# Attention state update moved from GpSimd, through the SBUF copy, to VectorE straight from PSUM; ScalarE's copy of the output sums narrowed to match

A Trainium2 kernel in raw Bass, reviewed for correctness before it was run.

## The reference

~~~python
import numpy as np
import jax
import jax.numpy as jnp
def _softmax(x, axis=-1):
    return jax.nn.softmax(x, axis=axis)
def _gelu(x):
    return jax.nn.gelu(x, approximate=True)
def _silu(x):
    return jax.nn.silu(x)
def _sigmoid(x):
    return jax.nn.sigmoid(x)
def _layernorm(x, axis=-1, eps=1e-05):
    m = jnp.mean(x, axis=axis, keepdims=True)
    v = jnp.var(x, axis=axis, keepdims=True)
    return (x - m) / jnp.sqrt(v + eps)
def _scatter_add(tgt, idx, src, axis=0):
    return tgt.at[idx].add(src)
def _segment_sum(src, seg, n):
    return jax.ops.segment_sum(src, seg, n)
kernel_name = 'mk_seq_preln_d1_jaxref_r8_a9350a'
def setup_inputs(seed: int=0):
    np.random.seed(seed)
    _w = jnp.asarray
    def _L0_attn_setup():
        import math
        import jax, jax.numpy as jnp
        import numpy as np
        NHEAD = 16
        HEAD_DIM = 64
        D_MODEL = 128
        B, T = (2, 512)
        def _cosformer(x, Wq, bq, Wk, bk, Wv, bv, Wo, bo):
            Bsz, Tlen, _ = x.shape
            H, dh = (NHEAD, HEAD_DIM)
            Q = (x @ Wq + bq).reshape(Bsz, Tlen, H, dh)
            K = (x @ Wk + bk).reshape(Bsz, Tlen, H, dh)
            V = (x @ Wv + bv).reshape(Bsz, Tlen, H, dh)
            Qp = jax.nn.relu(Q)
            Kp = jax.nn.relu(K)
            angles = math.pi / (2.0 * Tlen) * jnp.arange(Tlen, dtype=jnp.float32)
            cosw = jnp.cos(angles)[None, :, None, None]
            sinw = jnp.sin(angles)[None, :, None, None]
            Qc, Qs = (Qp * cosw, Qp * sinw)
            Kc, Ks = (Kp * cosw, Kp * sinw)
            tm = lambda a: jnp.moveaxis(a, 1, 0)
            Qc, Qs, Kc, Ks, Vt = (tm(Qc), tm(Qs), tm(Kc), tm(Ks), tm(V))
            S0 = jnp.zeros((Bsz, H, dh, dh), dtype=x.dtype)
            z0 = jnp.zeros((Bsz, H, dh), dtype=x.dtype)
            def step(carry, inp):
                S_cos, S_sin, z_cos, z_sin = carry
                qc, qs, kc, ks_, v = inp
                S_cos = S_cos + kc[..., :, None] * v[..., None, :]
                S_sin = S_sin + ks_[..., :, None] * v[..., None, :]
                z_cos = z_cos + kc
                z_sin = z_sin + ks_
                num = jnp.einsum('bhi,bhij->bhj', qc, S_cos) + jnp.einsum('bhi,bhij->bhj', qs, S_sin)
                den = jnp.sum(qc * z_cos + qs * z_sin, axis=-1)
                den = jnp.maximum(den, 1e-06)[..., None]
                return ((S_cos, S_sin, z_cos, z_sin), num / den)
            _, out = jax.lax.scan(step, (S0, S0, z0, z0), (Qc, Qs, Kc, Ks, Vt))
            out = jnp.moveaxis(out, 0, 1).reshape(Bsz, Tlen, H * dh)
            return out @ Wo + bo
        key = jax.random.key(seed)
        ks = jax.random.split(key, 9)
        HD = NHEAD * HEAD_DIM
        s_in = 1.0 / math.sqrt(D_MODEL)
        s_out = 1.0 / math.sqrt(HD)
        return {'x': jax.random.normal(ks[0], (B, T, D_MODEL), dtype=jnp.float32), 'Wq': jax.random.normal(ks[1], (D_MODEL, HD), dtype=jnp.float32) * s_in, 'bq': jnp.zeros((HD,), dtype=jnp.float32), 'Wk': jax.random.normal(ks[2], (D_MODEL, HD), dtype=jnp.float32) * s_in, 'bk': jnp.zeros((HD,), dtype=jnp.float32), 'Wv': jax.random.normal(ks[3], (D_MODEL, HD), dtype=jnp.float32) * s_in, 'bv': jnp.zeros((HD,), dtype=jnp.float32), 'Wo': jax.random.normal(ks[4], (HD, D_MODEL), dtype=jnp.float32) * s_out, 'bo': jnp.zeros((D_MODEL,), dtype=jnp.float32)}
    _L0_attn_in = _L0_attn_setup()
    def _L0_ffn_setup():
        import jax, jax.numpy as jnp
        import numpy as np
        B, S, D, E, F, TOP_K = (4, 256, 128, 8, 512, 2)
        key = jax.random.key(seed)
        k0, k1, k2, k3 = jax.random.split(key, 4)
        init = lambda k, shape, fan: (jax.random.normal(k, shape, jnp.float32) / np.sqrt(fan)).astype(jnp.float32)
        return {'x': jax.random.normal(k0, (B, S, D), jnp.float32), 'gate_w': init(k1, (D, E), D), 'w1': init(k2, (E, D, F), D), 'b1': jnp.zeros((E, F), jnp.float32), 'w2': init(k3, (E, F, D), F), 'b2': jnp.zeros((E, D), jnp.float32)}
    _L0_ffn_in = _L0_ffn_setup()
    _d = {'L0_attn_x': _L0_attn_in['x'], 'L0_attn_Wq': _L0_attn_in['Wq'], 'L0_attn_bq': _L0_attn_in['bq'], 'L0_attn_Wk': _L0_attn_in['Wk'], 'L0_attn_bk': _L0_attn_in['bk'], 'L0_attn_Wv': _L0_attn_in['Wv'], 'L0_attn_bv': _L0_attn_in['bv'], 'L0_attn_Wo': _L0_attn_in['Wo'], 'L0_attn_bo': _L0_attn_in['bo'], 'L0_ffn_gate_w': _L0_ffn_in['gate_w'], 'L0_ffn_w1': _L0_ffn_in['w1'], 'L0_ffn_b1': _L0_ffn_in['b1'], 'L0_ffn_w2': _L0_ffn_in['w2'], 'L0_ffn_b2': _L0_ffn_in['b2']}
    _x0 = _d['L0_attn_x']
    _d['L0_attn_x'] = jax.random.normal(jax.random.fold_in(jax.random.key(seed), 1), (1, 2048, 128), dtype=_x0.dtype)
    del _x0
    return _d
def reference(L0_attn_x, L0_attn_Wq, L0_attn_bq, L0_attn_Wk, L0_attn_bk, L0_attn_Wv, L0_attn_bv, L0_attn_Wo, L0_attn_bo, L0_ffn_gate_w, L0_ffn_w1, L0_ffn_b1, L0_ffn_w2, L0_ffn_b2):
    def _L0_attn_ref(x, Wq, bq, Wk, bk, Wv, bv, Wo, bo):
        import math
        import jax, jax.numpy as jnp
        import numpy as np
        NHEAD = 16
        HEAD_DIM = 64
        D_MODEL = 128
        B, T = (2, 512)
        def _cosformer(x, Wq, bq, Wk, bk, Wv, bv, Wo, bo):
            Bsz, Tlen, _ = x.shape
            H, dh = (NHEAD, HEAD_DIM)
            Q = (x @ Wq + bq).reshape(Bsz, Tlen, H, dh)
            K = (x @ Wk + bk).reshape(Bsz, Tlen, H, dh)
            V = (x @ Wv + bv).reshape(Bsz, Tlen, H, dh)
            Qp = jax.nn.relu(Q)
            Kp = jax.nn.relu(K)
            angles = math.pi / (2.0 * Tlen) * jnp.arange(Tlen, dtype=jnp.float32)
            cosw = jnp.cos(angles)[None, :, None, None]
            sinw = jnp.sin(angles)[None, :, None, None]
            Qc, Qs = (Qp * cosw, Qp * sinw)
            Kc, Ks = (Kp * cosw, Kp * sinw)
            tm = lambda a: jnp.moveaxis(a, 1, 0)
            Qc, Qs, Kc, Ks, Vt = (tm(Qc), tm(Qs), tm(Kc), tm(Ks), tm(V))
            S0 = jnp.zeros((Bsz, H, dh, dh), dtype=x.dtype)
            z0 = jnp.zeros((Bsz, H, dh), dtype=x.dtype)
            def step(carry, inp):
                S_cos, S_sin, z_cos, z_sin = carry
                qc, qs, kc, ks_, v = inp
                S_cos = S_cos + kc[..., :, None] * v[..., None, :]
                S_sin = S_sin + ks_[..., :, None] * v[..., None, :]
                z_cos = z_cos + kc
                z_sin = z_sin + ks_
                num = jnp.einsum('bhi,bhij->bhj', qc, S_cos) + jnp.einsum('bhi,bhij->bhj', qs, S_sin)
                den = jnp.sum(qc * z_cos + qs * z_sin, axis=-1)
                den = jnp.maximum(den, 1e-06)[..., None]
                return ((S_cos, S_sin, z_cos, z_sin), num / den)
            _, out = jax.lax.scan(step, (S0, S0, z0, z0), (Qc, Qs, Kc, Ks, Vt))
            out = jnp.moveaxis(out, 0, 1).reshape(Bsz, Tlen, H * dh)
            return out @ Wo + bo
        return _cosformer(x, Wq, bq, Wk, bk, Wv, bv, Wo, bo)
    def _L0_ffn_ref(x, gate_w, w1, b1, w2, b2):
        import jax, jax.numpy as jnp
        import numpy as np
        B, S, D, E, F, TOP_K = (4, 256, 128, 8, 512, 2)
        b, s, d = x.shape
        e = gate_w.shape[1]
        xf = x.reshape(-1, d)
        t = xf.shape[0]
        logits = xf @ gate_w
        top_w, top_idx = jax.lax.top_k(logits, TOP_K)
        top_w = jax.nn.softmax(top_w.astype(jnp.float32), axis=-1).astype(x.dtype)
        combine = jnp.zeros((t, e), x.dtype).at[jnp.arange(t)[:, None], top_idx].add(top_w)
        h = jax.nn.gelu(jnp.einsum('td,edf->tef', xf, w1) + b1, approximate=False)
        y = jnp.einsum('tef,efd->ted', h, w2) + b2
        out = jnp.einsum('ted,te->td', y, combine)
        return out.reshape(b, s, d)
    x = L0_attn_x
    x = x + _L0_attn_ref(_layernorm(x, axis=-1), L0_attn_Wq, L0_attn_bq, L0_attn_Wk, L0_attn_bk, L0_attn_Wv, L0_attn_bv, L0_attn_Wo, L0_attn_bo)
    x = x + _L0_ffn_ref(_layernorm(x, axis=-1), L0_ffn_gate_w, L0_ffn_w1, L0_ffn_b1, L0_ffn_w2, L0_ffn_b2)
    return x
_drawn_inputs = setup_inputs
def setup_inputs(seed=0):
    import zlib
    import numpy as np
    out = dict(_drawn_inputs(seed))
    spreads = {'L0_attn_bq': (0.0, 0.836),
     'L0_attn_bk': (0.0, 1.089),
     'L0_attn_bv': (0.0, 0.1),
     'L0_attn_bo': (0.0, 0.1),
     'L0_ffn_b1': (0.0, 0.1),
     'L0_ffn_b2': (0.0, 0.1)}
    factors = {}
    for name, (base, spread) in spreads.items():
        noise = np.random.default_rng([zlib.crc32(name.encode()), seed]).standard_normal(out[name].shape)
        drawn = base * np.exp(spread * noise) if base else spread * noise
        out[name] = jnp.asarray(drawn.astype(out[name].dtype))
    for name, factor in factors.items():
        out[name] = (out[name] * factor).astype(out[name].dtype)
    return out
~~~

## The kernel before

This version passed the check below.

Parts that the change does not touch are left out, as marked.

~~~python
import math
from contextlib import ExitStack
import numpy as np
import concourse.bass as bass
from concourse import mybir
ALU = mybir.AluOpType
ACT = mybir.ActivationFunctionType
F32 = mybir.dt.float32
F32R = mybir.dt.float32r
U32 = mybir.dt.uint32
P = 128
T, D = 2048, 128
H, DH = 16, 64
HD = H * DH
E, F = 8, 512
EPS = 1e-5
DEN_MIN = 1e-6
NC = T // P
SC = 4
NS = NC // SC
ST = SC * P
NP = H // 2
VW = DH + 1
CS = 2 * VW
GH = 4
NG = H // GH
FB = F // P
EJ = 2
QK_JOBS = 2 * NP
V_JOBS = 2 * SC
K_JOBS = 2 * SC
GROUPS = SC * NG
PH = 2 * GH
PAIRS = GROUPS // 2
V_AT = {2 * _m + 2: _m for _m in range(V_JOBS - 1)}
K_AT = {NP + 1 + _m: _m for _m in range(K_JOBS - 1)}
OT_AT, WO_AT, YT_AT, GATE_AT = 3, 5, 11, 14
STATS_AFTER, NORM_AFTER, NORMED_AFTER, YLOW_AFTER, BEST_AFTER = 1, 2, 3, 5, 6
STEPS = EJ * NS
AHEAD = 4
def step(n):
    return n % STEPS // NS, n % NS
def moe_block(nc, x, Wq, bq, Wk, bk, Wv, bv, Wo, bo, gate_w, w1, b1, w2, b2,
              c_rot, c_pair, c_ident, c_iota, out, rows):
    with ExitStack() as ctx:
        def sb(name, shape, dt=F32):
            return ctx.enter_context(nc.sbuf_tensor(name, shape, dt))
        def sem(name):
            return ctx.enter_context(nc.semaphore(name))
        ps = ctx.enter_context(nc.psum_tensor("ps", [P, 8, 512], F32))
# ... lines 51 to 75 left out
        am = sb("am", [P, 2, 2, PH // 2, P])
        state = sb("state", [P, NP, CS])
        tcs = sb("tcs", [P, 2, H, VW])
        rden = sb("rden", [P, 2, H])
        dmax = sb("dmax", [P, 2, H])
# ... lines 81 to 109 left out
        def sb_attn(name, shape):
            return attn.enter_context(nc.sbuf_tensor(name, shape, F32))
# ... lines 112 to 114 left out
        w_in = [kn[:, k, :] for k in (3, 1, 2)]
        os = sb_attn("os", [P, 2, 2, 2 * CS])
        vb = os[:].rearrange("p a r n -> p (a r n)")[:, 0:HD].rearrange("p (a n) -> p a n", a=2)
        vcs = sb_attn("vcs", [P, SC, H, 2, VW])
        attn.close()
# ... lines 120 to 163 left out
        am_ok = sem("am_ok")
        o_ps = sem("o_ps")
        os_ok = sem("os_ok")
        tcs_ok = sem("tcs_ok")
        st_ok = sem("st_ok")
        dmax_ok = sem("dmax_ok")
        rden_ok = sem("rden_ok")
# ... lines 171 to 220 left out
        def _(sp):
# ... lines 222 to 227 left out
            sp.dma_start(bv_all[:], bv.rearrange("(a n) -> a n", a=1).broadcast_to([P, HD])).then_inc(row_in, 16)
            sp.dma_start(gate_sb[:], gate_w).then_inc(row_in, 16)
            sp.dma_start(w_in[0], Wq).then_inc(wl_in[0], 16)
            for c in range(SC):
                sp.dma_start(pair[:, c, :], c_pair[:, c, :]).then_inc(pair_in[c], 16)
            sp.dma_start(bo_all[:], bo.rearrange("(a n) -> a n", a=1).broadcast_to([P, D])).then_inc(c_in, 16)
            for k in range(1, NS):
                sp.dma_start(x_sb[:, k * SC:(k + 1) * SC, :], xv[:, k * SC:(k + 1) * SC, :]).then_inc(x_in[k], 16)
            sp.dma_start(b2_sb[:], b2).then_inc(c_in, 16)
            sp.dma_start(iota[:], c_iota).then_inc(c_in, 16)
            sp.dma_start(wo_sb[:], Wo.rearrange("(b p) n -> p b n", p=P)).then_inc(c_in, 16)
            for j in range(EJ):
                sp.dma_start(w1_in[:, j, :], w1[j]).then_inc(w1_load[j], 16)
            def first_w2():
                sp.wait_ge(o_ps, NS * GROUPS)
                sp.wait_ge(st_ok, NS * GROUPS)
                for j in range(EJ):
                    sp.dma_start(w2_in[:, j, :, :], w2[j].rearrange("(b p) d -> p b d", p=P)).then_inc(w2_load[j], 16)
            with sp.Fori(1, NS) as i:
                for c in range(SC):
                    sp.wait_ge(am_ok, i * PAIRS - PAIRS + (c + 1) * 2)
                    sp.dma_start(pair[:, c, :], c_pair[:, bass.ds(i * SC + c, 1), :].rearrange("p a t -> p (a t)")
                                 ).then_inc(pair_in[c], 16)
                sp.wait_ge(cT_ok, i)
                sp.dma_start(rows[:, bass.ds(i * ST - ST, ST)], combT[:].rearrange("e c p -> e (c p)")
                             ).then_inc(comb_out, 16)
            first_w2()
            sp.wait_ge(cT_ok, NS)
            sp.dma_start(rows[:, (NS - 1) * ST:], combT[:].rearrange("e c p -> e (c p)")).then_inc(comb_out, 16)
            sp.wait_ge(comb_out, 16 * NS)
            for j in range(EJ):
                sp.dma_start(comb_row[:, j, (NS - 1) * ST:], rows[j:j + 1, (NS - 1) * ST:].broadcast_to([P, ST])
                             ).then_inc(comb_load[j], 16)
            with sp.Fori(1, E // EJ) as i:
                for j in range(EJ):
                    sp.wait_ge(w1hi_ok, i * EJ + (j + 1 - EJ))
                    sp.wait_ge(w1lo_ok, i * EJ + (j + 1 - EJ))
                    sp.dma_start(w1_in[:, j, :], w1[bass.ds(i * EJ + j, 1), :, :].rearrange("e d f -> d (e f)")
                                 ).then_inc(w1_load[j], 16)
                    sp.wait_ge(w2hi_ok, i * EJ + (j + 1 - EJ))
                    sp.wait_ge(w2lo_ok, i * EJ + (j + 1 - EJ))
                    sp.dma_start(w2_in[:, j, :, :], w2[bass.ds(i * EJ + j, 1), :, :].rearrange("e (b p) d -> p (e b) d", p=P)
                                 ).then_inc(w2_load[j], 16)
                for j in range(EJ):
                    sp.wait_ge(part_ok, i * STEPS + (j + 1 - EJ) * NS)
                    sp.dma_start(comb_row[:, j, :], rows[bass.ds(i * EJ + j, 1), :].broadcast_to([P, T])
                                 ).then_inc(comb_load[j], 16)
            ov = out.rearrange("a (c p) d -> p (a c) d", p=P)
            for k in range(NS):
                sp.wait_ge(out_ok, k + 1)
                sp.dma_start(ov[:, k * SC:(k + 1) * SC, :], acc[:, k * SC:(k + 1) * SC, :]).then_inc(stored, 16)
            sp.wait_ge(stored, 16 * NS)
        @block.gpsimd
        def _(pool):
            pool.memset(neg_half[:], -0.5).then_inc(memsets, 1)
            pool.memset(state[:], 0.0).then_inc(memsets, 1)
            pool.memset(x_sb[:, NC:, :], 0.0).then_inc(memsets, 1)
            pool.memset(mv[:, NC:, :], 0.0).then_inc(memsets, 1)
            pool.memset(rstd[:, NC:], 0.0).then_inc(memsets, 1)
            pool.wait_ge(memsets, 5)
            for k in range(NS):
                pool.wait_ge(var1, k + 1)
                pool.tensor_tensor(rstd[:, k * SC:(k + 1) * SC], veps[:, k * SC:(k + 1) * SC],
                                   neg_half[:, 0:SC], ALU.pow).then_inc(rstd1_ok, 1)
            def normalise(i, c):
                pool.wait_ge(rden_ok, i * SC + c + 1)
                if c >= 2:
                    pool.wait_ge(oT_ps, i * 2 * SC + 2 * (c - 1))
                pool.tensor_tensor(on[:, c % 2, :, :], tcs[:, c % 2, :, 0:DH],
                                   rden[:, c % 2, :, None].broadcast_to([P, H, DH]), ALU.mult
                                   ).then_inc(on_ok, 1)
            def tail(i):
                pool.wait_ge(var2, i + 1)
                pool.tensor_tensor(rstd2[:], veps2[:], neg_half[:, 0:SC], ALU.pow).then_inc(rstd2_ok, 1)
                pool.wait_ge(yThi_ok, i + 1)
                pool.tensor_copy(yTall[:, 0, bass.ds(i * ST, ST)], f32(yT_hi[:])).then_inc(yT_all, 1)
                pool.wait_ge(yTlo_ok, i + 1)
                pool.tensor_copy(yTall[:, 1, bass.ds(i * ST, ST)], f32(yT_lo[:])).then_inc(yT_all, 1)
            def carry(i, n):
                g = n % NG
                pool.wait_ge(os_ok, i * GROUPS + n + 1)
                pool.tensor_tensor(state[:, 2 * g:2 * g + 2, :], state[:, 2 * g:2 * g + 2, :],
                                   os[:, n % 2, :, CS:], ALU.add).then_inc(st_ok, 1)
            for c in range(SC):
                for n in range(c * NG, (c + 1) * NG):
                    carry(0, n)
                normalise(0, c)
            with pool.Fori(1, NS) as i:
                tail(i - 1)
                for c in range(SC):
                    for n in range(c * NG, (c + 1) * NG):
                        carry(i, n)
                    if c < 2:
                        pool.wait_ge(oT_ps, (i - 1) * 2 * SC + 2 * (c + SC - 1))
                    normalise(i, c)
            pool.wait_ge(st_ok, NS * GROUPS)
            pool.memset(accT[:], 0.0).then_inc(accT_zero, 1)
            pool.wait_ge(comb_out, 16 * (NS - 1))
            pool.wait_ge(v_rot, NS * V_JOBS)
            for j in range(EJ):
                pool.dma_start(comb_row[:, j, 0:(NS - 1) * ST], rows[j:j + 1, 0:(NS - 1) * ST]
                               .broadcast_to([P, (NS - 1) * ST])).then_inc(comb_early, 16)
            tail(NS - 1)
            def add(i, n):
                s = step(n)[1]
                pool.wait_ge(part_ok, i * STEPS + n + 1)
                pool.tensor_tensor(accT[:, s * ST:(s + 1) * ST], accT[:, s * ST:(s + 1) * ST],
                                   part[:, n % 2, :], ALU.add).then_inc(accT_ok, 1)
            pool.wait_ge(accT_zero, 1)
            for n in range(AHEAD - 1):
                add(0, n)
            with pool.Fori(0, E // EJ - 1) as i:
                for m in range(STEPS):
                    add(i, m + AHEAD - 1)
            for n in range(AHEAD - 1, NS):
                add(E // EJ - 1, n)
        @block.scalar
        def _(act):
            act.dma_start(brows[0:NP, :], bq.rearrange("(r p) -> r p", p=P)).then_inc(brow_in, 16)
            act.dma_start(brows[NP:2 * NP, :], bk.rearrange("(r p) -> r p", p=P)).then_inc(brow_in, 16)
            act.dma_start(brows[2 * NP:, :], b1.rearrange("e (b p) -> (e b) p", p=P)).then_inc(brow_in, 16)
            act.wait_ge(memsets, 1)
            act.activation(warm[:], neg_half[:, 0:1], ACT.Gelu)
            for k in (1, 2, 0):
                act.wait_ge(wl_in[k], 16)
                act.activation(w_hi[k][:], w_in[k], ACT.Copy).then_inc(whi_ok, 1)
                if k == 1:
                    act.wait_ge(bT_ps, 1)
                    act.activation(bcols[:], ps[:, 7, 0:2 * NP + E * FB], ACT.Copy).then_inc(bT_ok, 1)
                    act.wait_ge(xT_ps, 1)
                    act.activation(xT_hi[:], ps[:, 6, :], ACT.Copy).then_inc(xThi_ok, 1)
            act.wait_ge(row_in, 16 * 3)
            act.activation(gate_hi[:], gate_sb[:], ACT.Copy).then_inc(whi_ok, 1)
            act.wait_ge(bT_ok, 1)
            def turn_out(i, c):
                for half in range(2):
                    act.wait_ge(oT_ps, i * 2 * SC + 2 * c + half + 1)
                    act.activation(oT[:, c % 2, half * 4:half * 4 + 4, :],
                                   ps[:, 6 + half, :].rearrange("p (a b) -> p a b", b=P), ACT.Copy
                                   ).then_inc(oT_ok, 1)
            def front(i, tail):
                def keys(m):
                    act.wait_ge(kn_ps, i * K_JOBS + m + 1)
                    act.activation(kn[:, m // 2, (m % 2) * 512:(m % 2) * 512 + 512], ps[:, 5, :], ACT.Copy
                                   ).then_inc(kn_ok, 1)
                for j in range(QK_JOBS):
                    if j in K_AT:
                        keys(K_AT[j])
                    dst = (kT if j < NP else qT)[:, j % NP, :]
                    col = (NP if j < NP else 0) + j % NP
                    act.wait_ge(big_ps, i * QK_JOBS + j + 1)
                    act.activation(dst, ps[:, j % 4, :], ACT.Relu, bias=bcols[:, col:col + 1]).then_inc(big_ok, 1)
                    if tail and j == OT_AT:
                        turn_out(i - 1, SC - 1)
                    if tail and j == YT_AT:
                        act.wait_ge(yT_ps, i)
                        act.activation(yT_hi[:], ps[:, 6, :], ACT.Copy).then_inc(yThi_ok, 1)
                keys(K_JOBS - 1)
            def x_turned(i):
                act.wait_ge(xT_ps, i + 1)
                act.activation(xT_hi[:], ps[:, 6, :], ACT.Copy).then_inc(xThi_ok, 1)
            def comb_turned(i):
                act.wait_ge(cT_ps, i + 1)
                act.activation(combT[:], ps[0:E, 7, :].rearrange("p (a b) -> p a b", b=P), ACT.Copy).then_inc(cT_ok, 1)
            def out_sums(i, n):
                act.wait_ge(o_ps, i * GROUPS + n + 1)
                if n == 0:
                    act.wait_ge(v_rot, i * V_JOBS + V_JOBS)
                if n >= 2:
                    act.wait_ge(st_ok, i * GROUPS + n - 1)
                    act.wait_ge(tcs_ok, i * GROUPS + n - 1)
                act.activation(os[:, n % 2, :, :], ps[:, 2 + 2 * (n % 2):4 + 2 * (n % 2), CS:3 * CS],
                               ACT.Copy).then_inc(os_ok, 1)
            def attention(i, tail):
                for n in range(GROUPS - 2):
                    c, g = n // NG, n % NG
                    if g == 2 and c >= 1:
                        turn_out(i, c - 1)
                    out_sums(i, n)
                    if tail and n == 1:
                        act.wait_ge(gap_ok, i)
                        act.activation(th[:], gap[:], ACT.Tanh, scale=0.5).then_inc(th_ok, 1)
                    if tail and n == 3:
                        comb_turned(i - 1)
                    if n == GROUPS - 5:
                        x_turned(i + 1)
                turn_out(i, SC - 2)
                if tail:
                    act.wait_ge(comb_out, i * 16)
            def last_pair(i):
                out_sums(i, GROUPS - 2)
                out_sums(i, GROUPS - 1)
            front(0, False)
            attention(0, False)
            with act.Fori(1, NS) as i:
                last_pair(i - 1)
                front(i, True)
                attention(i, True)
            def w1_high(i, j):
                act.wait_ge(w1_load[j], i * 16 + 16)
                act.activation(b1_now[:, j * FB:(j + 1) * FB],
                               bcols[:, bass.ds((i * EJ + j) * FB + 2 * NP, FB)], ACT.Copy).then_inc(b1_ok, 1)
                act.activation(w1_hi[:, j, :], w1_in[:, j, :], ACT.Copy).then_inc(w1hi_ok, 1)
            def w2_high(i, j):
                act.wait_ge(w2_load[j], i * 16 + 16)
                act.activation(w2_hi[:, j, :, :], w2_in[:, j, :, :], ACT.Copy).then_inc(w2hi_ok, 1)
            def hidden(i, n, blocks=range(FB)):
                j = step(n)[0]
                if n % NS == 0:
                    act.wait_ge(b1_ok, i * EJ + n // NS + 1)
                for b in blocks:
                    act.wait_ge(h_ps, (i * STEPS + n) * FB + b + 1)
                    if n > 0:
                        act.wait_ge(hlo_ok, (i * STEPS + n - 1) * FB + b + 1)
                    act.activation(hT[:, b, :], ps[:, b, :], ACT.Gelu,
                                   bias=b1_now[:, j * FB + b:j * FB + b + 1]).then_inc(h_ok, 1)
                    if b >= 2:
                        odd = 1 if b == 2 else 3
                        if n >= 2 and b == 2:
                            act.wait_ge(y_ps, i * STEPS + n - 1)
                        act.wait_ge(h_ok, (i * STEPS + n) * FB + odd + 1)
                        act.activation(hT_hi[:, n % 2, odd, :], hT[:, odd, :], ACT.Copy).then_inc(hodd_ok, 1)
            w1_high(0, 0)
            last_pair(NS - 1)
            act.wait_ge(o_ps, NS * GROUPS)
            w2_high(0, 0)
            hidden(0, 0)
            turn_out(NS - 1, SC - 1)
            w1_high(0, 1)
            hidden(0, 1)
            hidden(0, 2)
            act.wait_ge(yT_ps, NS)
            act.activation(yT_hi[:], ps[:, 6, :], ACT.Copy).then_inc(yThi_ok, 1)
            w2_high(0, 1)
            act.wait_ge(gap_ok, NS)
            act.activation(th[:], gap[:], ACT.Tanh, scale=0.5).then_inc(th_ok, 1)
            hidden(0, 3, blocks=range(0, 2))
            comb_turned(NS - 1)
            hidden(0, 3, blocks=range(2, FB))
            with act.Fori(0, E // EJ - 1) as i:
                for m in range(STEPS):
                    hidden(i, m + AHEAD)
                    if m % NS == 1:
                        w1_high(i + 1, m // NS)
                    if m % NS == 2:
                        act.wait_ge(y_ps, i * STEPS + (m // NS + 1) * NS)
                        w2_high(i + 1, m // NS)
            for n in range(AHEAD, STEPS):
                hidden(E // EJ - 1, n)
        @block.vector
        def _(dve):
            def norm1_stats(k):
                dve.wait_ge(x_in[k], 16)
                for c in range(k * SC, (k + 1) * SC):
                    last = dve.bn_stats(st6[:, c, :], x_sb[:, c, :])
                last.then_inc(bn1_ok, 1)
                dve.wait_ge(bn1_ok, k + 1)
                for c in range(k * SC, (k + 1) * SC):
                    last = dve.bn_aggr(mv[:, c, :], st6[:, c, :])
                last.then_inc(mv1_ok, 1)
                dve.wait_ge(mv1_ok, k + 1)
                dve.tensor_scalar(veps[:, k * SC:(k + 1) * SC], mv[:, k * SC:(k + 1) * SC, 1], EPS, None, ALU.add
                                  ).then_inc(var1, 1)
            def normed(i):
                for c in range(SC):
                    dve.tensor_scalar(xh[:, c, :], x_sb[:, bass.ds(i * SC + c, 1), :].rearrange("p a d -> p (a d)"),
                                      mv[:, bass.ds(i * SC + c, 1), 0], rstd[:, bass.ds(i * SC + c, 1)],
                                      ALU.subtract, ALU.mult).then_inc(xh_ok, 1)
            def low_half(k, count):
                dve.wait_ge(whi_ok, count)
                dve.tensor_tensor(w_lo[k][:], w_in[k], f32(w_hi[k][:]), ALU.subtract).then_inc(wlo_ok, 1)
            def angles(i):
                dve.tensor_copy(cs4[:], rot[:, :, bass.ds(i * SC, SC)]).then_inc(cs_ok, 1)
            def x_low(i):
                dve.wait_ge(xThi_ok, i + 1)
                dve.tensor_tensor(xT_lo[:], ps[:, 6, :], f32(xT_hi[:]), ALU.subtract).then_inc(xTlo_ok, 1)
            def ones_columns(i):
                dve.wait_ge(cs_ok, i + 1)
                for c in range(SC):
                    for s in range(2):
                        last = dve.tensor_copy(vcs[:, c, :, s, DH], cs4[:, s, c:c + 1].broadcast_to([P, H]))
                last.then_inc(vone, 1)
            def values(i, m, tail):
                dve.wait_ge(v_ps, i * V_JOBS + m + 1)
                if tail and m == 0:
                    dve.wait_ge(st_ok, i * GROUPS)
                    dve.wait_ge(tcs_ok, i * GROUPS)
                if m >= 2:
                    dve.wait_ge(v_rot, i * V_JOBS + m - 1)
                dve.tensor_tensor(vb[:, m % 2, :], ps[:, 4, :], bv_all[:, (m % 2) * 512:(m % 2) * 512 + 512],
                                  ALU.add).then_inc(v_add, 1)
                dve.wait_ge(v_add, i * V_JOBS + m + 1)
                for s in range(2):
                    last = dve.tensor_scalar(vcs[:, m // 2, (m % 2) * 8:(m % 2) * 8 + 8, s, 0:DH],
                                             vb[:, m % 2, :].rearrange("p (h d) -> p h d", d=DH),
                                             cs4[:, s, m // 2:m // 2 + 1], None, ALU.mult)
                last.then_inc(v_rot, 1)
            def front(i, tail):
                angles(i)
                ones_columns(i)
                for m in range(V_JOBS):
                    if m == V_JOBS - 1:
                        if not tail:
                            dve.wait_ge(c_in, 16 * 4)
                        masked(i, 0)
                    if not tail and 4 <= m < NS + 3:
                        norm1_stats(m - 3)
                    values(i, m, tail)
                    if not tail and m == 0:
                        low_half(0, 3)
                        dve.wait_ge(whi_ok, 4)
                        dve.tensor_tensor(gate_lo[:], gate_sb[:], f32(gate_hi[:]), ALU.subtract).then_inc(wlo_ok, 1)
                    if tail and m == STATS_AFTER:
                        norm2_stats(i - 1)
                    if tail and m == NORM_AFTER:
                        norm2(i - 1)
                    if tail and m == NORMED_AFTER:
                        normed2(i - 1)
                    if tail and m == YLOW_AFTER:
                        y_low(i - 1)
                    if tail and m == BEST_AFTER:
                        best_two(i - 1)
            def masked(i, p):
                c = p // 2
                if p % 2 == 0:
                    dve.wait_ge(pair_in[c], i * 16 + 16)
                dve.wait_ge(sc_ps, i * PAIRS + p + 1)
                if p >= 2:
                    dve.wait_ge(o_ps, i * GROUPS + 2 * p - 2)
                dve.tensor_tensor(am[:, p % 2, :, :, :],
                                  ps[:, 0:2, :].rearrange("p r (q t) -> p r q t", t=P),
                                  pair[:, c, None, None, :].broadcast_to([P, 2, PH // 2, P]), ALU.mult).then_inc(am_ok, 1)
            def taken(i, n, opening=False):
                c, g = n // NG, n % NG
                if g == 0 and c >= 2:
                    dve.wait_ge(on_ok, i * SC + c - 1)
                dve.wait_ge(os_ok, i * GROUPS + n + 1)
                ob = ps[:, 2 + 2 * (n % 2):4 + 2 * (n % 2), 0:CS]
                taker = tcs[:, c % 2, g * GH:(g + 1) * GH, :].rearrange("p (r b) v -> p r (b v)", r=2)
                if opening:
                    dve.tensor_copy(taker, ob).then_inc(tcs_ok, 1)
                else:
                    dve.scalar_tensor_tensor(out=taker, in0=os[:, n % 2, :, 0:CS], scalar=cs4[:, 2, c:c + 1],
                                             in1=ob, op0=ALU.mult, op1=ALU.add).then_inc(tcs_ok, 1)
                if g == NG - 1:
                    dve.wait_ge(tcs_ok, i * GROUPS + n + 1)
                    dve.tensor_scalar(dmax[:, c % 2, :], tcs[:, c % 2, :, DH], cs4[:, 3, c:c + 1], None, ALU.max
                                      ).then_inc(dmax_ok, 1)
                    dve.wait_ge(dmax_ok, i * SC + c + 1)
                    dve.reciprocal(rden[:, c % 2, :], dmax[:, c % 2, :]).then_inc(rden_ok, 1)
            def residual(i, c):
                dve.wait_ge(wo_ps, i * SC + c + 1)
                dve.tensor_tensor(x2[:, c, :], ps[:, 7, 0:D], x2[:, c, :], ALU.add).then_inc(x2_ok, 1)
            def norm2_stats(i):
                residual(i, SC - 1)
                dve.wait_ge(x2_ok, i * SC + SC)
                dve.memset(holder[:], 0.0)
                for c in range(SC):
                    last = dve.bn_stats(st62[:, c, :], x2[:, c, :])
                last.then_inc(bn2_ok, 1)
            def norm2(i):
                dve.wait_ge(bn2_ok, i + 1)
                dve.memset(holder[:], 0.0)
                for c in range(SC):
                    last = dve.bn_aggr(mv2[:, c, :], st62[:, c, :])
                last.then_inc(mv2_ok, 1)
                dve.wait_ge(mv2_ok, i + 1)
                dve.tensor_scalar(veps2[:], mv2[:, :, 1], EPS, None, ALU.add).then_inc(var2, 1)
            def normed2(i):
                dve.wait_ge(rstd2_ok, i + 1)
                for c in range(SC):
                    last = dve.tensor_scalar(yh[:, c, :], x2[:, c, :], mv2[:, c, 0:1], rstd2[:, c:c + 1],
                                             ALU.subtract, ALU.mult)
                last.then_inc(yh_ok, 1)
            def y_low(i):
                dve.wait_ge(yThi_ok, i + 1)
                dve.tensor_tensor(yT_lo[:], ps[:, 6, :], f32(yT_hi[:]), ALU.subtract).then_inc(yTlo_ok, 1)
            def best_two(i):
                dve.wait_ge(lg_ps, i + 1)
                dve.tensor_copy(lg[:], ps[:, 7, 0:SC * E].rearrange("p (c e) -> p c e", e=E)).then_inc(lg_ok, 1)
                dve.wait_ge(lg_ok, i + 1)
                dve.memset(holder[:], 0.0)
                for c in range(SC):
                    last = dve.max(top[:, c, :], lg[:, c, :])
                last.then_inc(top_ok, 1)
                dve.wait_ge(top_ok, i + 1)
                dve.tensor_tensor(gap[:], top[:, :, 0], top[:, :, 1], ALU.subtract).then_inc(gap_ok, 1)
                for c in range(SC):
                    last = dve.max_index(idx[:, c, :], top[:, c, :], lg[:, c, :])
                last.then_inc(idx_ok, 1)
                dve.wait_ge(idx_ok, i + 1)
                dve.tensor_copy(idxf[:], idx[:, :, 0:2]).then_inc(idxf_ok, 1)
            def combine(i):
                dve.wait_ge(idxf_ok, i + 1)
                dve.wait_ge(th_ok, i + 1)
                dve.tensor_scalar(wts[:, 0, :], th[:], 0.5, 0.5, ALU.mult, ALU.add)
                dve.tensor_scalar(wts[:, 1, :], th[:], -0.5, 0.5, ALU.mult, ALU.add).then_inc(wts_ok, 1)
                each = [P, 2, SC, E]
                dve.tensor_tensor(hot[:], iota[:, None, None, :].broadcast_to(each),
                                  idxf[:].rearrange("p c k -> p k c")[:, :, :, None].broadcast_to(each),
                                  ALU.is_equal).then_inc(hot_ok, 1)
                dve.wait_ge(wts_ok, i + 1)
                dve.wait_ge(hot_ok, i + 1)
                dve.tensor_tensor(hot[:], hot[:], wts[:, :, :, None].broadcast_to(each), ALU.mult).then_inc(hotw_ok, 1)
                dve.wait_ge(hotw_ok, i + 1)
                dve.tensor_tensor(comb[:], hot[:, 0, :, :], hot[:, 1, :, :], ALU.add).then_inc(comb_ok, 1)
            def open_sum(i):
                dve.wait_ge(b2_ps, i + 1)
                dve.tensor_tensor(acc[:, bass.ds(i * SC, SC), :], ps[:, 6, :].rearrange("p (c d) -> p c d", d=D),
                                  x2[:], ALU.add).then_inc(acc0_ok, 1)
            def open_residual(i):
                dve.tensor_tensor(x2[:], x_sb[:, bass.ds(i * SC, SC), :],
                                  bo_all[:, None, :].broadcast_to([P, SC, D]), ALU.add).then_inc(x2_open, 1)
            def finish(i):
                taken(i, GROUPS - 2)
                taken(i, GROUPS - 1)
                residual(i, SC - 2)
            def attention(i, tail):
                for p in range(1, PAIRS):
# ... lines 647 to 654 left out
                    for n in (2 * p - 2, 2 * p - 1):
                        taken(i, n, opening=not tail and n < NG)
                    if tail and p == 1:
                        combine(i - 1)
# ... lines 659 to 713 left out
            def add_last(k):
                dve.wait_ge(accT_ok, E * NS - NS)
                dve.wait_ge(part_ok, E * NS - NS + k + 1)
                dve.tensor_tensor(accT[:, k * ST:(k + 1) * ST], accT[:, k * ST:(k + 1) * ST],
                                  part[:, k % 2, :], ALU.add).then_inc(accT_end, 1)
            def store(k):
                dve.wait_ge(back_ps, k + 1)
                dve.tensor_tensor(acc[:, k * SC:(k + 1) * SC, :], ps[:, 6 + k % 2, :].rearrange("p (c d) -> p c d", d=D),
                                  acc[:, k * SC:(k + 1) * SC, :], ALU.add).then_inc(out_ok, 1)
            w1_low(0, 0)
            finish(NS - 1)
            dve.wait_ge(o_ps, NS * GROUPS)
            w2_low(0, 0)
            halves(0, 0)
# ... lines 728 to 763 left out
        def _(pe):
# ... lines 765 to 774 left out
            def front(i, tail):
# ... lines 776 to 805 left out
                for j in range(QK_JOBS):
                    if tail and j == 2:
                        pe.wait_ge(tcs_ok, i * GROUPS)
                    if j in K_AT:
                        keys(K_AT[j])
# ... lines 811 to 838 left out
            def before(i, n):
                c, g = n // NG, n % NG
                if n == 1:
                    pe.wait_ge(v_add, i * V_JOBS + V_JOBS)
                    pe.wait_ge(kn_ok, i * K_JOBS + K_JOBS)
                if n >= 2:
                    pe.wait_ge(tcs_ok, i * GROUPS + n - 1)
                if c >= 1:
                    pe.wait_ge(st_ok, i * GROUPS + n - NG + 1)
                for q in range(2):
                    for r in range(2):
                        rows = slice(64 * r, 64 * r + 64)
                        mm(ps[:, 2 + 2 * (n % 2) + r, 0:2 * CS].rearrange("p (s b v) -> p b s v", s=2, b=2)[:, q, :, :],
                           qT[rows, 2 * g + q, c * P:(c + 1) * P],
                           state[rows, 2 * g + q, :].rearrange("p (s v) -> p s v", s=2),
                           start=(q == 0), stop=False, skip_group_check=True)
            def within(i, n, opening):
                c, g = n // NG, n % NG
                pe.wait_ge(am_ok, i * PAIRS + n // 2 + 1)
                if opening and n == 1:
                    pe.wait_ge(v_add, i * V_JOBS + V_JOBS)
                    pe.wait_ge(kn_ok, i * K_JOBS + K_JOBS)
                if opening and n >= 2:
                    pe.wait_ge(tcs_ok, i * GROUPS + n - 1)
                if g == 0:
                    pe.wait_ge(v_rot, i * V_JOBS + 2 * c + 2)
                    pe.wait_ge(kn_ok, i * K_JOBS + 2 * c + 2)
                    pe.wait_ge(vone, i + 1)
                for q in range(2):
                    for r in range(2):
                        for t in (64, 0):
                            mm(ps[t:t + 64, 2 + 2 * (n % 2) + r, q * VW:q * VW + VW],
                               am[:, n // 2 % 2, r, (2 * g + q) % (PH // 2), t:t + 64],
                               vcs[:, c, g * GH + 2 * r + q, 0, :],
                               start=(opening and q == 0), stop=True, skip_group_check=True)
                for q in range(2):
                    for r in (1, 0):
                        last = mm(ps[64 * r:64 * r + 64, 2 + 2 * (n % 2) + q, 2 * CS:3 * CS],
                                  kn[:, c, (2 * g + q) * P + r * DH:(2 * g + q) * P + (r + 1) * DH],
                                  vcs[:, c, g * GH + 2 * r + q, :, :].rearrange("p s v -> p (s v)"),
                                  start=True, stop=True, skip_group_check=True)
                last.then_inc(o_ps, 1)
            def outputs(i, p, opening=False):
                for n in (2 * p, 2 * p + 1):
# ... lines 883 to 957 left out
            def hidden(i, n, first=False, blocks=range(FB)):
# ... lines 959 to 962 left out
                for b in blocks:
                    if first and b == 2:
                        pe.wait_ge(tcs_ok, NS * GROUPS)
                    if n > 0:
                        pe.wait_ge(h_ok, (i * STEPS + n - 1) * FB + b + 1)
# ... lines 968 to 1026 left out
_INS = ["L0_attn_x", "L0_attn_Wq", "L0_attn_bq", "L0_attn_Wk", "L0_attn_bk", "L0_attn_Wv", "L0_attn_bv",
        "L0_attn_Wo", "L0_attn_bo", "L0_ffn_gate_w", "L0_ffn_w1", "L0_ffn_b1", "L0_ffn_w2", "L0_ffn_b2"]
def shape_constants():
# ... lines 1030 to 1037 left out
    iota = np.tile(np.arange(E, dtype=np.float32), (P, 1))
    return {"c_rot": rot, "c_pair": pair, "c_ident": np.eye(P, dtype=np.float32), "c_iota": iota}
def heads_in_blocks(a):
    parts = a.reshape(-1, NG, 2, 2, DH).transpose(0, 1, 3, 2, 4)
    return np.ascontiguousarray(parts).reshape(a.shape)
def kernel(**inputs):
# ... lines 1044 to 1050 left out
    args = [nc.dram_tensor(n, a.shape, mybir.dt.from_np(a.dtype), kind="ExternalInput").ap()
            for n, a in arrays.items()]
    out = nc.dram_tensor("out", (1, T, D), F32, kind="ExternalOutput").ap()
    rows = nc.dram_tensor("rows", (E, T), F32).ap()
# ... lines 1055 to 1058 left out
~~~

## The change

The running attention state was updated in two hops: ScalarE copied both the sine sums and the key-value products out of PSUM into `os`, and GpSimd then added the products to `state`. This version lets VectorE add the products (`2 * CS:3 * CS`) directly from PSUM into `state` inside `taken`, starting as soon as `o_ps` says the matmuls are done. ScalarE then copies only `CS:2 * CS`, half as much per group, and in the attention loops GpSimd keeps only the normalisation and the tail. Waits on `st_ok` that guarded GpSimd's reads of `os` are dropped from ScalarE and VectorE.

~~~diff
--- before.py
+++ after.py
@@ -302,22 +302,13 @@
                 pool.wait_ge(yThi_ok, i + 1)
                 pool.tensor_copy(yTall[:, 0, bass.ds(i * ST, ST)], f32(yT_hi[:])).then_inc(yT_all, 1)
                 pool.wait_ge(yTlo_ok, i + 1)
                 pool.tensor_copy(yTall[:, 1, bass.ds(i * ST, ST)], f32(yT_lo[:])).then_inc(yT_all, 1)
-            def carry(i, n):
-                g = n % NG
-                pool.wait_ge(os_ok, i * GROUPS + n + 1)
-                pool.tensor_tensor(state[:, 2 * g:2 * g + 2, :], state[:, 2 * g:2 * g + 2, :],
-                                   os[:, n % 2, :, CS:], ALU.add).then_inc(st_ok, 1)
             for c in range(SC):
-                for n in range(c * NG, (c + 1) * NG):
-                    carry(0, n)
                 normalise(0, c)
             with pool.Fori(1, NS) as i:
                 tail(i - 1)
                 for c in range(SC):
-                    for n in range(c * NG, (c + 1) * NG):
-                        carry(i, n)
                     if c < 2:
                         pool.wait_ge(oT_ps, (i - 1) * 2 * SC + 2 * (c + SC - 1))
                     normalise(i, c)
             pool.wait_ge(st_ok, NS * GROUPS)
@@ -393,11 +384,10 @@
                 act.wait_ge(o_ps, i * GROUPS + n + 1)
                 if n == 0:
                     act.wait_ge(v_rot, i * V_JOBS + V_JOBS)
                 if n >= 2:
-                    act.wait_ge(st_ok, i * GROUPS + n - 1)
                     act.wait_ge(tcs_ok, i * GROUPS + n - 1)
-                act.activation(os[:, n % 2, :, :], ps[:, 2 + 2 * (n % 2):4 + 2 * (n % 2), CS:3 * CS],
+                act.activation(os[:, n % 2, :, 0:CS], ps[:, 2 + 2 * (n % 2):4 + 2 * (n % 2), CS:2 * CS],
                                ACT.Copy).then_inc(os_ok, 1)
             def attention(i, tail):
                 for n in range(GROUPS - 2):
                     c, g = n // NG, n % NG
@@ -509,9 +499,8 @@
                 last.then_inc(vone, 1)
             def values(i, m, tail):
                 dve.wait_ge(v_ps, i * V_JOBS + m + 1)
                 if tail and m == 0:
-                    dve.wait_ge(st_ok, i * GROUPS)
                     dve.wait_ge(tcs_ok, i * GROUPS)
                 if m >= 2:
                     dve.wait_ge(v_rot, i * V_JOBS + m - 1)
                 dve.tensor_tensor(vb[:, m % 2, :], ps[:, 4, :], bv_all[:, (m % 2) * 512:(m % 2) * 512 + 512],
@@ -560,11 +549,14 @@
             def taken(i, n, opening=False):
                 c, g = n // NG, n % NG
                 if g == 0 and c >= 2:
                     dve.wait_ge(on_ok, i * SC + c - 1)
+                dve.wait_ge(o_ps, i * GROUPS + n + 1)
+                ob = ps[:, 2 + 2 * (n % 2):4 + 2 * (n % 2), 0:CS]
+                dve.tensor_tensor(state[:, 2 * g:2 * g + 2, :], ps[:, 2 + 2 * (n % 2):4 + 2 * (n % 2), 2 * CS:3 * CS],
+                                  state[:, 2 * g:2 * g + 2, :], ALU.add).then_inc(st_ok, 1)
+                taker = tcs[:, c % 2, g * GH:(g + 1) * GH, :].rearrange("p (r b) v -> p r (b v)", r=2)
                 dve.wait_ge(os_ok, i * GROUPS + n + 1)
-                ob = ps[:, 2 + 2 * (n % 2):4 + 2 * (n % 2), 0:CS]
-                taker = tcs[:, c % 2, g * GH:(g + 1) * GH, :].rearrange("p (r b) v -> p r (b v)", r=2)
                 if opening:
                     dve.tensor_copy(taker, ob).then_inc(tcs_ok, 1)
                 else:
                     dve.scalar_tensor_tensor(out=taker, in0=os[:, n % 2, :, 0:CS], scalar=cs4[:, 2, c:c + 1],
~~~

## The check

The check is the build for the chip, then a run in the instruction-level simulator with its race detector on. The run must end, and the outputs must be finite and agree with the reference within bounds. The ways it can end:

A. it passes
B. a data race: two accesses to the same memory (SBUF, PSUM or DRAM) that nothing orders, a PSUM bank conflict among them
C. a semaphore race: a wait that different increments can meet, or an increment or clear that is not ordered with a wait and can change what the wait sees
D. deadlock or hang: instructions wait on each other for ever, whether the build finds the cycle, the simulator stops, or the run times out
E. NaN or inf turns up in an output or on the way
F. wrong values: finite, but they differ from the reference by more than the check allows
G. a read of memory that was never written or still holds another tile's data, or an access out of bounds
H. the build refuses the kernel: no space, an operand or instruction that the hardware rules do not allow, or a check of the builder such as low-precision accumulation
I. the chip stops the program with an error

## The review, before the run

**Least trusted: the PSUM banks of group n, read by ScalarE and VectorE together.**
- ScalarE's `out_sums` waits `act.wait_ge(o_ps, i * GROUPS + n + 1)`. It then reads `ps[:, 2 + 2 * (n % 2):4 + 2 * (n % 2), CS:2 * CS]`.
- VectorE's `taken` now waits for the same value, `dve.wait_ge(o_ps, i * GROUPS + n + 1)`. It then reads the same two banks at `2 * CS:3 * CS`.
- For n = 0, both engines are released by `o_ps` = 1. ScalarE reads banks 2 and 3 at columns 130 to 259, and VectorE reads them at columns 260 to 389, both on all 128 partitions.
- `dve.wait_ge(os_ok, ...)` now stands after the state add, so nothing orders the two reads in either direction. The same holds in all 64 groups, with banks 4 and 5 for odd n.
- The old code put the `os_ok` wait before VectorE's only PSUM read in `taken`, so the two engines took turns.
- The columns are disjoint and both accesses are reads, so no value is at stake by address. The Trainium skill's page "PSUM — Partial Sum Buffer" says that two engines on one bank and quadrant collide even for two reads of different columns, and that the reads can return wrong data.
- In the visible code, other PSUM fills with these two readers are serialised: `x_low` waits on `xThi_ok` and `y_low` on `yThi_ok`. The old kernel's pass therefore does not show that concurrent reads are tolerated.
- The remaining doubt is whether the detector counts two reads as a bank conflict.

**Bank reuse by PE.** Group n waits for `tcs_ok` at n-1, which covers group n-2. VectorE's `tcs` write follows its state add in program order and also follows `os_ok`. Both readers are finished before PE writes. Safe.

**`state`.**
- WAR: `before(i, n)` precedes the matmul that raises `o_ps`, and the add waits for that. Safe.
- RAW to PE: for c >= 1, `before` waits on `st_ok`. For c = 0, PE has already waited for `tcs_ok >= i * GROUPS`, which follows every add of the previous trip. Safe.
- RAW on VectorE, n to n+4: the wait on `tcs_ok` at `g == NG - 1` lies between them. Safe.
- Initial zero: GpSimd waits for `memsets` 5 before producing `rstd1_ok`. VectorE needs that `rstd` before any attention work; its wait is in lines not shown, which this change does not touch. Safe.

**`os` and `vb` alias.** GpSimd no longer reads `os`. ScalarE's rewrite waits for `tcs_ok`, which covers VectorE's read of n-2. `values` on a new trip waits for `tcs_ok >= i * GROUPS`, and that implies all `os_ok`. For n = 0, ScalarE still waits for `v_rot`. The dropped `st_ok` waits are not needed.

**Counts.** `taken` raises `st_ok` once per group, 16 per trip and 64 in all. The final waits for `NS * GROUPS` on SP and GpSimd are met. VectorE is now the only incrementer, and nothing clears the semaphore.

**Deadlock.** VectorE's new `o_ps` wait was already implied by `os_ok`. PE's `st_ok` wait trails its `tcs_ok` wait by two groups. No cycle.

**FFN buffers laid over attention storage.**
- GpSimd's last `normalise` waits for `rden_ok` 16. That covers every `tcs` write and `os` copy before `accT` is cleared.
- On SP, the final `st_ok` no longer implies ScalarE's last `os` copy. The bytes involved are `os[..., 0:CS]`, which VectorE already read unordered with that DMA in the passing version, so `w2_in` cannot lie over them.

**Shapes and operands.** The PSUM slice is [P, 2, 130], as is `state[:, 2 * g:2 * g + 2, :]`. Bank q matches state block 2g+q, as before. There is one PSUM input, and 3 * CS = 390 fits a 512-column bank. Safe.

**Numerics and unwritten reads.** It is the same fp32 add without the intermediate copy. The opening read of `CS:2 * CS` existed before. Outside `vb`, `os[..., CS:]` is never read now.

Chances: A 0.28, B 0.64, C 0.01, D 0.02, E 0.01, F 0.01, G 0.01, H 0.01, I 0.01.
Forecast: B.

## The result

The version failed with a data race.

~~~text
PsumBankConflict: PSUM bank conflict (core 0): Activation READ(ps) and the earlier DVE READ(ps) both use PSUM bank 2, partitions 0-31, and nothing orders them: the earlier instruction is DVE instruction #81 and engine Activation is only synchronized with DVE instructions through #79. Two engines may not access one 2048-byte PSUM bank within the same 32-partition quadrant at the same time, reads included and whether or not their bytes overlap (here partitions 0-127 on DVE and 0-127 on Activation): the bank is one single-ported RAM per partition and the hardware does not arbitrate. On trn2 the NEFF runs to completion and NRT reports TRAINIUM_NC_ERROR_TYPE_PSUM_COLLISION (NRT_EXEC_COMPLETED_WITH_ERR, code 1004), a colliding read can return corrupted data and a colliding Activation or DVE write is mostly dropped; measured for every pairing of a PE write, an Activation read or write and a DVE read or write in one block, clean across quadrants and across banks. Order the two with a semaphore wait, or put them on different banks. (neuron-cc's scheduler fences such pairs, in a pass concourse does not run; Tile serializes the accesses to each PSUM bank.)
Prior Instruction I-1276 : DVE TensorTensor wait:S[o_ps]>=1 out=[dt.float32@state_set:[[1040, 128], [1, 260]]] in=[dt.float32@ps_set+1284:[[4096, 128], [512, 2], [1, 130]], dt.float32@state_set:[[1040, 128], [1, 260]]] op=AluOpType.add  update:S[st_ok]++1
Current Instruction I-418 : ACT Activation wait:S[v_rot]>=8 out=[dt.float32@os_set:[[1040, 128], [260, 2], [1, 130]]] in=[dt.float32@ps_set+1154:[[4096, 128], [512, 2], [1, 130]], 0, 1, 0] func=ActivationFunctionType.Copy  update:S[os_ok]++1
~~~

## The repair

A later version passed the same check. Against the failing version:

~~~diff
--- before.py
+++ after.py
@@ -544,24 +544,23 @@
                 if p >= 2:
                     dve.wait_ge(o_ps, i * GROUPS + 2 * p - 2)
                 dve.tensor_tensor(am[:, p % 2, :, :, :],
                                   ps[:, 0:2, :].rearrange("p r (q t) -> p r q t", t=P),
                                   pair[:, c, None, None, :].broadcast_to([P, 2, PH // 2, P]), ALU.mult).then_inc(am_ok, 1)
             def taken(i, n, opening=False):
                 c, g = n // NG, n % NG
                 if g == 0 and c >= 2:
                     dve.wait_ge(on_ok, i * SC + c - 1)
-                dve.wait_ge(o_ps, i * GROUPS + n + 1)
+                dve.wait_ge(os_ok, i * GROUPS + n + 1)
                 ob = ps[:, 2 + 2 * (n % 2):4 + 2 * (n % 2), 0:CS]
                 dve.tensor_tensor(state[:, 2 * g:2 * g + 2, :], ps[:, 2 + 2 * (n % 2):4 + 2 * (n % 2), 2 * CS:3 * CS],
                                   state[:, 2 * g:2 * g + 2, :], ALU.add).then_inc(st_ok, 1)
                 taker = tcs[:, c % 2, g * GH:(g + 1) * GH, :].rearrange("p (r b) v -> p r (b v)", r=2)
-                dve.wait_ge(os_ok, i * GROUPS + n + 1)
                 if opening:
                     dve.tensor_copy(taker, ob).then_inc(tcs_ok, 1)
                 else:
                     dve.scalar_tensor_tensor(out=taker, in0=os[:, n % 2, :, 0:CS], scalar=cs4[:, 2, c:c + 1],
                                              in1=ob, op0=ALU.mult, op1=ALU.add).then_inc(tcs_ok, 1)
                 if g == NG - 1:
                     dve.wait_ge(tcs_ok, i * GROUPS + n + 1)
                     dve.tensor_scalar(dmax[:, c % 2, :], tcs[:, c % 2, :, DH], cs4[:, 3, c:c + 1], None, ALU.max
                                       ).then_inc(dmax_ok, 1)
~~~

## Which parts matter

Each of these was run through the same check:

- only the part of the repair at lines 553 to 553 (from `dve.wait_ge(o_ps, i * GROUPS + n + 1)`) of the failing version: passed the check
- only the part of the repair at lines 558 to 558 (from `dve.wait_ge(os_ok, i * GROUPS + n + 1)`) of the failing version: failed with a data race, as before

## Why

**The fault.** The state add was moved to VectorE and made to read PSUM directly. It was placed behind a semaphore that also releases ScalarE onto the same banks. In the failing version, `taken` waits with `dve.wait_ge(o_ps, i * GROUPS + n + 1)` and then adds `ps[:, 2 + 2 * (n % 2):4 + 2 * (n % 2), 2 * CS:3 * CS]` into `state`. ScalarE's `out_sums` has `act.wait_ge(o_ps, i * GROUPS + n + 1)` and then copies columns `CS:2 * CS` of those same two banks. One `o_ps` value releases both engines, and `dve.wait_ge(os_ok, i * GROUPS + n + 1)` stands only after the state add.

**The message, by arithmetic.** `VW` is 65 and `CS` is 130.
- VectorE's operand is `ps_set+1284`, which is 2 × 512 + 260: bank 2, column `2 * CS`.
- ScalarE's operand is `ps_set+1154`, which is 2 × 512 + 130: bank 2, column `CS`.
- VectorE's `wait:S[o_ps]>=1` and ScalarE's `wait:S[v_rot]>=8` both fit i = 0, n = 0. ScalarE waits on `v_rot` only when n is 0, and `V_JOBS` is 8.

Both instructions cover partitions 0-127 and span banks 2 and 3. The tool names bank 2 and partitions 0-31.

ScalarE's `v_rot` wait orders it after VectorE's value work, which is earlier VectorE code. It says nothing about the state add, which comes later in VectorE's stream. That agrees with ScalarE being synchronised through #79 while the add is #81. The listing does not show which instruction #79 is.

The deleted `act.wait_ge(st_ok, i * GROUPS + n - 1)` would not order this pair. It applies only for n >= 2, and it covers the add of group n-2.

**The repair.** Line 553 decides. Changing its wait from `o_ps` to `os_ok` alone passed the check. ScalarE raises `os_ok` when its copy of group n completes, so VectorE's state add now starts after that read. The `o_ps` condition is not lost, because ScalarE waited for the same `o_ps` value before the copy that raises `os_ok`.

In the other direction, within a trip, ScalarE's next use of these banks is group n+2, which waits for `tcs_ok` to cover group n. VectorE raises that `tcs_ok` after the state add in its own stream. This is a real order between the two accesses, not a silenced check.

Removing the later `os_ok` wait at line 558 does not mend the fault. On its own it failed as before, and it would also leave VectorE's read of `os` without a wait on ScalarE's copy; with line 553 changed the later wait is redundant.

**The rest of the change.** The line-553 version passed with everything else as it was: the dropped `st_ok` waits, the narrowed `os` copy and the removed GpSimd `carry`. None of these fails the check.

**Not settled.** The failing run reports one conflict, at the first group. Nothing in the code shown orders the pair in any of the 64 groups, with banks 4 and 5 for odd n, but no run lists them and some lines are left out. No run shows whether the outputs would have been wrong, or what time the repair gives back by starting the add after the copy.

## On a chip

Yes, whenever the two reads overlap in time: the Trainium skill's page "PSUM — Partial Sum Buffer" records ScalarE-read with VectorE-read on one bank and quadrant as a `PSUM_COLLISION`, with the run ending in status 1004 and colliding reads mostly returning wrong data, even at disjoint columns. Here that could corrupt `os` or the running `state`. This rests on that page and the tool message; this kernel was not run on a chip.

## The review in hindsight

The review was right in letter and place. The step that decided it was noticing that `dve.wait_ge(os_ok, ...)` "now stands after the state add, so nothing orders the two reads in either direction". It then judged the pair by bank rather than by column. Its columns, 130 to 259 and 260 to 389 in banks 2 and 3 at n = 0, match the two operands in the message.

One statement was loose. "For n = 0, both engines are released by `o_ps` = 1" leaves out ScalarE's extra wait on `v_rot`, which the review mentions only later, under the `os` and `vb` alias. It should have been closed in the same place: `v_rot` is raised by VectorE before the state add, so it cannot order the pair.

The 0.28 left on a pass came from doubt whether the detector counts two reads as a conflict. The message answers that with "reads included".

The items it called safe agree with the run in which only line 553 was changed and the check passed.

## What to carry to other kernels

When work moves to an engine that reads PSUM directly, list every other engine that reads or writes the same bank in the same phase. Require an order between each pair that shares a 32-partition quadrant of that bank, even if all are reads of different columns. Two consumers released by one producer's semaphore are ordered after the producer but not, by that semaphore, with each other. If an engine already waits for the other reader's completion, check that the new access stands after that wait, and that the other reader's next access to the bank in turn waits for the new one. Here using `os_ok` in place of `o_ps` at line 553 passed the check.
